# Linear attention followed by a selective-scan block, over eight images

A Trainium2 kernel in raw Bass, and a series of changes to it. Each change is traced through the code, then its result is given.

The kernel takes eight images through group normalisation and linear attention (`front`, `mid`), then through a gated selective-scan layer (`tail`, the scan in `unit`, `back`). Each engine runs its own chains, whose `yield` numbers place every step among the four `side()` calls of each of the eight scan groups per batch. In `tail` one PSUM bank, `F2`, holds in turn the convolution, the gate, the time-step projection, an exponential and the `wBC` projection; a softplus of the time step is built from `rl`, `ab`, that exponential, `lnu` and the rounding correction `cor`. `delta` and `bc` go through DRAM scratch so that the sync engine can broadcast them back into `dlt`, `Bs` and `Cs`. All order between engines comes from named semaphores, most of them raised once per batch or per group and awaited at counts such as `b + 1`; the helper `wait` issues nothing for a constant count of zero or less.

## The inputs

The reference program's inputs, by name, type and shape:

~~~text
x: float32 [8, 128, 16, 16]
L0_conv_sin: float32 [256, 16]
L0_conv_cos: float32 [256, 16]
L0_conv_w_qkvo: float32 [512, 128]
L0_conv_b_qkvo: float32 [512]
L0_conv_w_lepe: float32 [128, 1, 5, 5]
L0_conv_b_lepe: float32 [128]
L0_conv_w_proj: float32 [128, 128]
L0_conv_b_proj: float32 [128]
L1_conv_norm_w: float32 [128]
L1_conv_norm_b: float32 [128]
L1_conv_W_in: float32 [128, 32]
L1_conv_conv_w: float32 [64, 1, 4]
L1_conv_conv_b: float32 [64]
L1_conv_W_x: float32 [34, 64]
L1_conv_W_dt: float32 [64, 2]
L1_conv_b_dt: float32 [64]
L1_conv_A_log: float32 [64, 16]
L1_conv_D: float32 [64]
L1_conv_W_out: float32 [32, 64]
L1_conv_proj_w: float32 [128, 128]
L1_conv_proj_b: float32 [128]
L1_conv_skip_scale: float32 [1]
~~~

## The kernel

This version passes the check below. Parts that the changes do not touch are left out, as marked.

~~~python
from contextlib import ExitStack
import concourse.bass as bass
from concourse import mybir
F32 = mybir.dt.float32
BF16 = mybir.dt.bfloat16
ALU = mybir.AluOpType
ACT = mybir.ActivationFunctionType
AX_X = mybir.AxisListType.X
P = 128
B, C, H, W = 8, 128, 16, 16
T = H * W
HEADS, HD = 8, 16
Q, CM = 4, 32
DI, DS, DCONV, DTR = 64, 16, 4, 2
GROUPS, DD = 8, 8
KS, PAD = 5, 2
WP = W + 2 * PAD
PATCH = ((0, 0), (0, 1), (0, 3), (1, 3))
PLACES = ((0, 0), (0, 1), (1, -1), (1, 1), (2, 0), (3, -1), (3, 1), (4, 0))
ROUNDS = len(PLACES)
SHIFTS = [y * WP + x for y, x in PATCH]
GN_EPS = LN_EPS = 1e-5
LOADS = 4
def columns(widths):
    at, out = 0, {}
    for name, width in widths:
        out[name] = (at, width)
        at += width
    return out, at
# ... lines 30 to 34 left out
CC, CC_COLS = columns([("group", P), ("eps", 1), ("ident", P), ("head", P), ("headq", P), ("rot", P), ("groupsum", P),
                       ("center", P), ("mean", P), ("half", P), ("zeps", 1), ("pick", 4 * P), ("place", P),
                       ("ident32", CM)])
def block_kernel(nc, x, w0, w1, cc, out):
    with ExitStack() as ctx:
        def sb(name, shape, dt=F32):
            return ctx.enter_context(nc.sbuf_tensor(name, shape, dt))
        sems = {}
        def S(name):
            if name not in sems:
                sems[name] = ctx.enter_context(nc.semaphore(name))
            return sems[name]
        X = sb("X", [P, B, T])
# ... lines 48 to 63 left out
        vpad = sb("vpad", [P, WP * WP + SHIFTS[-1]])
        V4 = sb("V4", [P, Q, WP * WP])
        t1, t2 = sb("t1", [P, 2, T]), sb("t2", [P, 2, T])
        QKR = [sb(f"QKR_{j}", [P, 2, T]) for j in range(2)]
        lz, zS = sb("lz", [P, T]), [sb(f"zS_{j}", [P, T]) for j in range(2)]
        KVT, KVM = sb("KVT", [P, 4, P]), [sb(f"KVM_{j}", [P, P]) for j in range(2)]
        u1, u2, u3 = sb("u1", [P, T]), sb("u2", [P, T]), sb("u3", [P, T])
        x1sq, gi, ga, nv, lnv, rs = (sb(n, [P, w]) for n, w in (
            ("x1sq", T), ("gi", 2), ("ga", 2), ("nv", 1), ("lnv", 1), ("rs", 1)))
        xg, sq, lr, rr, xl = (sb(n, [P, T]) for n in ("xg", "sq", "lr", "rr", "xl"))
        XN = [sb(f"XN_{j}", [P, DCONV - 1 + T]) for j in range(2)]
        XN4 = sb("XN4", [P, Q, T])
        xk = [sb(f"xk_{j}", [P, T]) for j in range(2)]
        xs = [sb(f"xs_{j}", [P, 2, T]) for j in range(2)]
        zs = [sb(f"zs_{j}", [P, 2, T]) for j in range(2)]
        ab, rl, lnu, um1, cor, dl1 = (sb(n, [P, 2 * T]) for n in ("ab", "rl", "lnu", "um1", "cor", "dl1"))
        delta = sb("delta", [P, 2 * T])
        du = [sb(f"du_{j}", [P, 2 * T]) for j in range(2)]
        dlt = [sb(f"dlt_{k}", [P, 4, T]) for k in range(LOADS)]
        bc = sb("bc", [2 * 2 * DS, 2 * T])
        Bs = [sb(f"Bs_{j}", [P, 2, 2 * T]) for j in range(2)]
        Cs = [sb(f"Cs_{j}", [P, 2, 2 * T]) for j in range(2)]
        dec = [sb(f"dec_{j}", [P, 4, T]) for j in range(4)]
        hst = [sb(f"hst_{j}", [P, 4 * T]) for j in range(4)]
        y2 = sb("y2", [P, 2, T])
        sq2, lr2, rr2, xl2 = (sb(n, [P, T]) for n in ("sq2", "lr2", "rr2", "xl2"))
        F0, F1, F2, Y = (ctx.enter_context(nc.psum_tensor(n, [P, 512], F32)) for n in ("F0", "F1", "F2", "Y"))
        DU = ctx.enter_context(nc.psum_tensor("DU", [P, 2, 2, 2 * T], F32))
        def flat(ap):
            return ap.rearrange("p a t -> p (a t)")
        def wt(name, i=0, n=None, rows=P):
            for tile, table in ((W0s, W0), (W1s, W1), (CCs, CC)):
                if name in table:
                    a, w = table[name]
                    n = w if n is None else n
                    return tile[0:rows, a + i:a + i + n]
        def wait(eng, name, count):
            if not isinstance(count, int) or count > 0:
                eng.wait_ge(S(name), count)
        def begin(chain, b, j, at=0):
            steps = chain(b, j)
            return [steps, at + next(steps, IDLE), at]
        def segment(works, s):
            for work in works:
                while work[1] == s:
                    work[1] = work[2] + next(work[0], IDLE)
        def periods(eng, chains, start, unit, finish):
            weights, front, mid, tail, back = chains
            def run(works, last):
                for s in range(last):
                    segment(works, s)
# ... lines 115 to 139 left out
        SIDES = 4
        SEGMENTS = SIDES * GROUPS
        IDLE = 100 * SEGMENTS
        PROLOGUE = ((18, 48, 88), (48, 88), (90,), (29,))
        LAG = 1
        LEAD = 2
        v_dram = nc.dram_tensor("v_scratch", [P, WP * WP + SHIFTS[-1]], F32).ap()
        xn_dram = nc.dram_tensor("xn_scratch", [P, DCONV - 1 + T], F32).ap()
        delta_dram = nc.dram_tensor("delta_scratch", [2, DI, 2, 2 * T], F32).ap()
        bc_dram = nc.dram_tensor("bc_scratch", [2, DS, 2 * 2 * T], F32).ap()
# ... lines 150 to 153 left out
        def _(sp):
            sp.dma_start(X[:, 0:1, :], x_dram[:, 0:1, :]).then_inc(S("x0_loaded"), 16)
            cc_first = CC["ident"][0]
            sp.dma_start(CCs[:, 0:cc_first], cc[:, 0:cc_first]).then_inc(S("group_loaded"), 16)
            cc_split = CC["pick"][0]
            sp.dma_start(CCs[:, cc_first:cc_split], cc[:, cc_first:cc_split]).then_inc(S("cc_loaded"), 16)
            sp.dma_start(X[:, 1:, :], x_dram[:, 1:, :]).then_inc(S("x_loaded"), 16)
            sp.dma_start(CCs[:, cc_split:], cc[:, cc_split:]).then_inc(S("w1_loaded"), 16)
            sp.dma_start(W1s[:], w1).then_inc(S("w1_loaded"), 16)
            def front(b, j):
                yield 11
                sp.wait_ge(S("vpad_ready"), b + 1)
                sp.dma_start(v_dram, vpad[:]).then_inc(S("v_out"), 16)
                yield 20
                sp.wait_ge(S("v_out"), 16 * (b + 1))
                for n, off in enumerate(SHIFTS):
                    sp.dma_start(V4[CM * n:CM * n + CM, :, :],
                                 v_dram[:, off:off + WP * WP].rearrange("(q c) n -> c q n", q=Q)).then_inc(
                                     S("v_shifted"), 16)
            def mid(b, j):
                yield 24
                sp.wait_ge(S("xn_ready"), b + 1)
                sp.dma_start(xn_dram, XN[j][:]).then_inc(S("xn_out"), 16)
                yield 24
                sp.wait_ge(S("xn_out"), 16 * (b + 1))
                for k in range(DCONV):
                    sp.dma_start(XN4[CM * k:CM * k + CM, :, :],
                                 xn_dram[:, k:k + T].rearrange("(q c) t -> c q t", q=Q)).then_inc(S("xn_shifted"), 16)
            def spill(b, j):
                sp.wait_ge(S("delta_ready"), b + 1)
                wait(sp, "decay_ready", GROUPS * (b - 1))
                for half in range(2):
                    sp.dma_start(delta_dram[j, :, half, :], delta[DI * half:DI * half + DI, :]).then_inc(
                        S("delta_out"), 16)
            def tail(b, j):
                first = isinstance(b, int) and b == 0
                yield 9
                sp.wait_ge(S("bc_ready"), b + 1)
                sp.dma_start(bc_dram.rearrange("w s (h n) -> h (w s) n", h=2), bc[:]).then_inc(S("bc_out"), 16)
                if first:
                    yield 9
                    spill(b, j)
                yield 11
                sp.wait_ge(S("bc_out"), 16 * (b + 1))
                for which, copies in enumerate((Bs[j], Cs[j])):
                    sp.dma_start(flat(copies[:]), bc_dram[which].unsqueeze(1).broadcast_to(
                        [DS, DD, 2 * 2 * T])).then_inc(S("bc_copied"), 16)
                if not first:
                    yield 14
                    spill(b, j)
            def back(b, j):
                yield 31
                sp.wait_ge(S("f2_read"), b + 2)
                sp.dma_start(out_dram[:, bass.ds(b, 1), :], X[:, bass.ds(b, 1), :]).then_inc(S("stored"), 16)
            def load_delta(b, j, g):
                if g == 0:
                    sp.wait_ge(S("delta_out"), 16 * 2 * (b + 1))
                wait(sp, "decay_ready", GROUPS * b + g - LOADS + 1)
                rows = delta_dram[j, DD * g:DD * g + DD].rearrange("d h n -> d (h n)")
                sp.dma_start(flat(dlt[g % LOADS][:]), rows.unsqueeze(0).broadcast_to([DS, DD, 4 * T])).then_inc(
                    S(f"delta_copied_{g % LOADS}"), 16)
            def start():
                for g in range(LOADS):
                    load_delta(0, 0, g)
            def unit(b, j, g, side, more):
                side()
                side()
                if g + LOADS < GROUPS:
                    load_delta(b, j, g + LOADS)
                elif more:
                    load_delta(b + 1, 1 - j, g + LOADS - GROUPS)
                side()
                side()
            def weights(b, j):
                yield from ()
            periods(sp, (weights, front, mid, tail, back), start, unit, lambda: None)
            sp.wait_ge(S("stored"), 16 * B)
        @block.tensor
        def _(pe):
            mm = nc.tensor.matmul
            def setup():
                pe.wait_ge(S("group_loaded"), 16)
                averages(0, 0, 1, F0)
                pe.wait_ge(S("cc_loaded"), 16)
                pe.wait_ge(S("wqkvo_loaded"), 16)
            def averages(k, lo, hi, bank):
                pe.wait_ge(S("gin_ready"), k + 1)
                mm(bank[:, 0:2 * (hi - lo)], wt("group"), gin[:, lo:hi, :].rearrange("p b s -> p (b s)"),
                   start=True, stop=True).then_inc(S("gavg_done"), 1)
# ... lines 243 to 255 left out
            def front(b, j):
# ... lines 257 to 273 left out
                pe.wait_ge(S("kk_ready"), b + 1)
                mm(F0[:], wt("rot"), flat(QK[:]), start=True, stop=True).then_inc(S("rot_done"), 1)
                yield 20
                pe.wait_ge(S("mk_ready"), b + 1)
# ... lines 278 to 322 left out
            def quarters(half):
                return XN4[:].rearrange("p (a h) t -> p a h t", h=2)[:, :, half, :]
            def tail(b, j):
                yield 4
                pe.wait_ge(S("xn_shifted"), 16 * DCONV * (b + 1))
                wait(pe, "bc_ready", b)
                wait(pe, "f2_read", max(1, b - 1) if isinstance(b, int) else b - 1)
                for half in range(2):
                    last = mm(F2[DI * half:DI * half + DI, :], wtap[:], quarters(half), start=True, stop=True)
                last.then_inc(S("xp_done"), 1)
                yield 5
                pe.wait_ge(S("xs_ready"), b + 1)
                for kg in range(2):
                    for i in range(Q):
                        half, qq = divmod(i, 2)
                        last = mm(F2[CM * i:CM * i + CM, T * kg:T * kg + T], wt("wz", CM * kg, CM),
                                  XN4[:, 2 * qq + half, :], start=True, stop=True)
                last.then_inc(S("z_done"), 1)
                yield 6
                pe.wait_ge(S("zs_ready"), b + 1)
                mm(F2[:], wdt[:], flat(xs[j][:]), start=True, stop=True).then_inc(S("dt_done"), 1)
                yield 8
                pe.wait_ge(S("lnu_ready"), b + 1)
                pe.wait_ge(S("cor_ready"), b + 1)
                mm(F2[0:2 * 2 * DS, :], wt("wBC"), flat(xs[j][:]), start=True, stop=True).then_inc(S("bc_done"), 1)
            def back(b, j):
                yield 16
                pe.wait_ge(S("y2_ready"), b + 1)
                pe.wait_ge(S("xk_ready"), b + 1)
                pe.wait_ge(S("f2_read"), b + 1)
                pe.wait_ge(S("bc_ready"), min(b + 3, B) if isinstance(b, int) else b + 3)
                for kg in range(2):
                    mm(F2[:, 0:T], cwout[:, kg, :], y2[:, kg, :], start=(kg == 0), stop=False)
                mm(F2[:, 0:T], wt("center"), xk[j][:], start=False, stop=True).then_inc(S("xc2_done"), 1)
                yield 24
                pe.wait_ge(S("sq2_ready"), b + 1)
                mm(F2[:, T:2 * T], wt("mean"), sq2[:], start=True, stop=True).then_inc(S("var2_done"), 1)
                yield 28
                pe.wait_ge(S("xl2_ready"), b + 1)
                mm(F2[:, 0:T], wt("pw"), xl2[:], start=True, stop=True).then_inc(S("proj2_done"), 1)
            def broadcast_du(u, j, g):
                wait(pe, "h_ready", u - 1)
                kg, s4 = divmod(g, 4)
                for half in range(2):
                    p0 = DI * half + CM * kg
                    last = mm(DU[:, g % 2, half, :], wt("pick", P * s4, P)[p0:p0 + CM], du[j][p0:p0 + CM, :],
                              start=True, stop=True)
                last.then_inc(S("du_bc"), 1)
            def collect(b, j, g):
                pe.wait_ge(S("hc_ready"), GROUPS * b + g + 1)
                if g == 0:
                    wait(pe, "y2_ready", b)
# ... lines 375 to 384 left out
            def start():
                pe.wait_ge(S("du_ready"), 1)
                broadcast_du(0, 0, 0)
            def unit(b, j, g, side, more):
                u = GROUPS * b + g
                side()
                if g + 1 < GROUPS:
                    broadcast_du(u + 1, j, g + 1)
                elif more:
                    pe.wait_ge(S("du_ready"), b + 2)
                    broadcast_du(u + 1, 1 - j, 0)
                side()
                side()
                if g >= LAG:
                    collect(b, j, g - LAG)
                elif not isinstance(b, int) or b > 0:
                    collect(b - 1, 1 - j, GROUPS + g - LAG)
                side()
            def finish():
                for g in range(GROUPS - LAG, GROUPS):
                    collect(B - 1, 1, g)
# ... lines 406 to 408 left out
        def _(act):
# ... lines 410 to 413 left out
            def setup():
                nc.scalar.preload_act_table_set("natural_log_exp_and_others")
                act.wait_ge(S("group_loaded"), 16)
                deviations(0, 0, 1)
                act.wait_ge(S("cc_loaded"), 16)
                act.wait_ge(S("wqkvo_loaded"), 16)
                act.wait_ge(S("vpad_zero"), 1)
                act.wait_ge(S("borders_zero"), 6)
            def deviations(k, lo, hi):
                act.wait_ge(S("gnv_ready"), k + 1)
                af(gln[:, lo:hi, :], gnv[:, lo:hi, :], ACT.Ln, bias=wt("eps"), scale=-1.0).then_inc(S("gln_ready"), 1)
                act.wait_ge(S("gln_ready"), k + 1)
                af(grs[:, lo:hi, :], gln[:, lo:hi, :], ACT.Exp, scale=-0.5).then_inc(S("grs_ready"), 1)
            def front(b, j):
                yield 2
                act.wait_ge(S("qk_done"), b + 1)
                for i in range(2):
                    bias, src = wt("bqkvo", i, 1), F0[:, T * i:T * i + T]
                    af(e_qk[:, i, :], src, ACT.Exp, bias=bias)
                    af(r_qk[:, i, :], src, ACT.Relu, bias=bias).then_inc(S("qk_act"), 1)
                yield 8
                act.wait_ge(S("q_ready"), b + 1)
                af(Mq[:], wt("headq"), ACT.Copy, scale=qsum[:]).then_inc(S("mq_ready"), 1)
                yield 10
                act.wait_ge(S("vo_done"), b + 1)
                wait(act, "lepe_done", b)
                af(vpad[:, 0:WP * WP].rearrange("p (h w) -> p h w", h=WP)[:, PAD:PAD + H, PAD:PAD + W],
                   F0[:, 0:T].rearrange("p (h w) -> p h w", h=H),
                   ACT.Identity, bias=wt("bqkvo", 2, 1)).then_inc(S("vpad_ready"), 1)
                yield 10
                af(vS[:], F0[:, 0:T], ACT.Identity, bias=wt("bqkvo", 2, 1))
                yield 10
                wait(act, "u3_ready", b - 1)
                af(oS[j][:], F0[:, T:2 * T], ACT.Identity, bias=wt("bqkvo", 3, 1)).then_inc(S("o_ready"), 1)
                yield 14
                act.wait_ge(S("nmx_ready"), b + 1)
                af(Ex[:], F0[:, 0:T], ACT.Exp, bias=nmx[:], accum_out=sumE[:]).then_inc(S("exp_eff"), 1)
                yield 17
                act.wait_ge(S("kk_ready"), b + 1)
                af(Mk[:], wt("head"), ACT.Copy, scale=ksum[:]).then_inc(S("mk_ready"), 1)
                yield 20
                act.wait_ge(S("den_done"), b + 1)
                wait(act, "u1_ready", b - 1)
                af(lz[:], F0[:, 0:T], ACT.Ln, bias=wt("zeps")).then_inc(S("lz_ready"), 1)
                yield 28
                act.wait_ge(S("lz_ready"), b + 1)
                af(zS[j][:], lz[:], ACT.Exp, scale=-1.0).then_inc(S("zS_ready"), 1)
                yield 28
                act.wait_ge(S("kvT_done"), b + 1)
                nc.scalar.copy(flat(KVT[:]), F0[:]).then_inc(S("kvT_ready"), 1)
            def mid(b, j):
                yield 13
                act.wait_ge(S("x1_ready"), b + 1)
                af(x1sq[:].unsqueeze(1), X[:, bass.ds(b, 1), :], ACT.Square, accum_out=gi[:, 1:2]).then_inc(
                    S("gi_ready"), 1)
                yield 16
                act.wait_ge(S("nv_ready"), b + 1)
                af(lnv[:], nv[:], ACT.Ln, bias=wt("eps"), scale=-1.0).then_inc(S("lnv_ready"), 1)
                yield 16
                act.wait_ge(S("lnv_ready"), b + 1)
                af(rs[:], lnv[:], ACT.Exp, scale=-0.5).then_inc(S("rs_ready"), 1)
                yield 18
                act.wait_ge(S("xc_done"), b + 1)
                af(sq[:], F1[:, 0:T], ACT.Square).then_inc(S("sq_ready"), 1)
                yield 20
                act.wait_ge(S("var_done"), b + 1)
                af(lr[:], F1[:, T:2 * T], ACT.Ln, bias=wt("eps")).then_inc(S("lr_ready"), 1)
                yield 20
                act.wait_ge(S("lr_ready"), b + 1)
                af(rr[:], lr[:], ACT.Exp, scale=-0.5).then_inc(S("rr_ready"), 1)
                yield 23
                act.wait_ge(S("xl_ready"), b + 1)
                wait(act, "z_done", b)
                wait(act, "xk_ready", b - 1)
                af(XN[j][:, DCONV - 1:], xl[:], ACT.Identity, bias=wt("lnb")).then_inc(S("xn_ready"), 1)
            def tail(b, j):
                yield 4
                act.wait_ge(S("xp_done"), b + 1)
                wait(act, "y_summed", GROUPS * (b - 1))
                af(flat(xs[j][:]), F2[:], ACT.Silu, bias=wt("convb")).then_inc(S("xs_ready"), 1)
                act.wait_ge(S("z_done"), b + 1)
                wait(act, "y2_ready", b - 1)
                af(flat(zs[j][:]), F2[:], ACT.Silu).then_inc(S("zs_ready"), 1)
                nc.scalar.preload_act_table_set("natural_log_exp_and_others")
                yield 4
                act.wait_ge(S("dt_done"), b + 1)
                wait(act, "delta_ready", b)
                af(rl[:], F2[:], ACT.Relu, bias=wt("bdt"))
                af(ab[:], F2[:], ACT.Abs, bias=wt("bdt")).then_inc(S("abs_ready"), 1)
                yield 4
                act.wait_ge(S("abs_ready"), b + 1)
                af(F2[:], ab[:], ACT.Exp, scale=-1.0).then_inc(S("em_ready"), 1)
                yield 5
                act.wait_ge(S("em_ready"), b + 1)
                wait(act, "cor_ready", b)
                af(um1[:], F2[:], ACT.Identity, bias=1.0)
                yield 5
                wait(act, "dl1_ready", b)
                af(lnu[:], F2[:], ACT.Ln, bias=1.0).then_inc(S("lnu_ready"), 1)
                yield 8
                act.wait_ge(S("bc_done"), b + 1)
                wait(act, "bc_copied", 16 * 2 * b)
                wait(act, "hc_ready", GROUPS * (b - 1))
                nc.scalar.copy(bc[:], F2[0:2 * 2 * DS, :]).then_inc(S("bc_ready"), 1)
                yield 16
                wait(act, "xc2_done", b - 1)
                af(xk[j][:], XN[j][:, DCONV - 1:], ACT.Copy, scale=wt("skip")).then_inc(S("xk_ready"), 1)
            def back(b, j):
                yield 23
                act.wait_ge(S("xc2_done"), b + 1)
                af(sq2[:], F2[:, 0:T], ACT.Square).then_inc(S("sq2_ready"), 1)
                yield 25
                act.wait_ge(S("var2_done"), b + 1)
                af(lr2[:], F2[:, T:2 * T], ACT.Ln, bias=wt("eps")).then_inc(S("lr2_ready"), 1)
                yield 25
                act.wait_ge(S("lr2_ready"), b + 1)
                af(rr2[:], lr2[:], ACT.Exp, scale=-0.5).then_inc(S("rr2_ready"), 1)
            def decay(b, g):
                wait(act, "h_ready", GROUPS * b + g - 3)
                act.wait_ge(S(f"delta_copied_{g % LOADS}"), 16 * (GROUPS // LOADS * b + g // LOADS + 1))
                af(dec[g % 4][:, :, 1:T], dlt[g % LOADS][:, :, 1:T], ACT.Exp, scale=negA[:, g:g + 1]).then_inc(
                    S("decay_ready"), 1)
            def start():
                act.wait_ge(S("negA_ready"), 1)
                for g in range(LEAD):
                    decay(0, g)
            def unit(b, j, g, side, more):
                side()
                side()
                if g + LEAD < GROUPS:
                    decay(b, g + LEAD)
                elif more:
                    decay(b + 1, g + LEAD - GROUPS)
                side()
                side()
            def weights(b, j):
                yield 10
                deviations(1, 1, B)
                yield 23
                act.wait_ge(S("w0_loaded"), 16)
                act.wait_ge(S("w1_loaded"), 32)
                af(negA0[:], wt("alog"), ACT.Exp).then_inc(S("expA"), 1)
            setup()
            periods(act, (weights, front, mid, tail, back), start, unit, lambda: None)
        @block.gpsimd
        def _(pool):
# ... lines 560 to 563 left out
            for tile in dec:
                nc.gpsimd.memset(tile[:, :, 0:1], 0.0).then_inc(S("borders_zero"), 1)
            pool.wait_ge(S("w0_loaded"), 16)
            def front(b, j):
                yield 20
                pool.wait_ge(S("kk_ready"), b + 1)
                tt(t1[:], QK[:], wt("cos").unsqueeze(1).broadcast_to([P, 2, T]), ALU.mult).then_inc(S("t1_ready"), 1)
                yield 22
                pool.wait_ge(S("t1_ready"), b + 1)
                pool.wait_ge(S("t2_ready"), b + 1)
                wait(pool, "res_done", b - 1)
                tt(QKR[j][:], t1[:], t2[:], ALU.add).then_inc(S("rope_ready"), 1)
            def mid(b, j):
                yield 10
                pool.wait_ge(S("u2_ready"), b + 1)
                pool.wait_ge(S("o_ready"), b + 1)
                tt(u3[:], u2[:], oS[j][:], ALU.mult).then_inc(S("u3_ready"), 1)
            def tail(b, j):
                yield 8
                pool.wait_ge(S("cor_ready"), b + 1)
                pool.wait_ge(S("lnu_ready"), b + 1)
                tt(dl1[:], lnu[:], cor[:], ALU.subtract).then_inc(S("dl1_ready"), 1)
                yield 12
                pool.wait_ge(S("dl1_ready"), b + 1)
                wait(pool, "delta_out", 16 * 2 * b)
                tt(delta[:], dl1[:], rl[:], ALU.add).then_inc(S("delta_ready"), 1)
                pool.wait_ge(S("delta_ready"), b + 1)
                wait(pool, "du_bc", GROUPS * (b - 1))
                tt(du[j][:], delta[:], flat(xs[j][:]), ALU.mult).then_inc(S("du_ready"), 1)
            def back(b, j):
                yield from ()
            def unit(b, j, g, side, more):
                side()
                side()
                u = GROUPS * b + g
                pool.wait_ge(S("h_ready"), u + 1)
                if g == 0:
                    pool.wait_ge(S("bc_copied"), 16 * 2 * (b + 1))
                tt(hst[g % 4][:], hst[g % 4][:], flat(Cs[j][:]), ALU.mult).then_inc(S("hc_ready"), 1)
                side()
                side()
            def weights(b, j):
                yield from ()
            periods(pool, (weights, front, mid, tail, back), lambda: None, unit, lambda: None)
        @block.vector
        def _(dve):
            v = nc.vector
            def setup():
                statistics(0, 0, 1, F0)
                dve.wait_ge(S("cc_loaded"), 16)
                dve.wait_ge(S("borders_zero"), 6)
            def statistics(k, lo, hi, bank):
# ... lines 616 to 622 left out
                means = gmv[:, lo:hi, 0:1]
                v.tensor_tensor(gsq[:, lo:hi, :], means, means, ALU.mult).then_inc(S("gsq_ready"), 1)
                v.tensor_copy(gin[:, lo:hi, 0:1], means)
                dve.wait_ge(S("gsq_ready"), 2 * k + 1)
                v.tensor_tensor(gin[:, lo:hi, 1:2], gsq[:, lo:hi, :], gmv[:, lo:hi, 1:2], ALU.add).then_inc(
                    S("gin_ready"), 1)
                dve.wait_ge(S("gavg_done"), k + 1)
# ... lines 630 to 632 left out
                averages = gavg[:, lo:hi, 0:1]
                v.tensor_tensor(gsq[:, lo:hi, :], averages, averages, ALU.mult).then_inc(S("gsq_ready"), 1)
                dve.wait_ge(S("gsq_ready"), 2 * k + 2)
                v.tensor_tensor(gnv[:, lo:hi, :], gsq[:, lo:hi, :], gavg[:, lo:hi, 1:2], ALU.subtract).then_inc(
                    S("gnv_ready"), 1)
            def weights(b, j):
# ... lines 639 to 646 left out
                v.tensor_tensor(wtap[:], wt("wxp"), wt("convw"), ALU.mult)
                v.tensor_scalar(dsel[:].rearrange("p a m -> p (a m)"), wt("ident"), wt("D"), None, ALU.mult).then_inc(
                    S("weights_ready"), 1)
                yield 24
                dve.wait_ge(S("wprod_done"), 1)
                v.tensor_tensor(wdt[:], F2[:, 0:P], wt("half"), ALU.mult)
                v.tensor_copy(flat(cwout[:]), F2[:, T:2 * T])
                v.tensor_tensor(bout[:], F2[:, P:P + 1], wt("pb"), ALU.add).then_inc(S("f2_read"), 1)
                yield 24
                dve.wait_ge(S("expA"), 1)
                v.tensor_scalar(negA[:], negA0[:], -1.0, None, ALU.mult).then_inc(S("negA_ready"), 1)
            def front(b, j):
                yield 1
                dve.wait_ge(S("grs_ready"), 1 if isinstance(b, int) and b == 0 else 2)
                wait(dve, "vo_done", b)
                v.tensor_scalar(xg0[:].unsqueeze(1), X[:, bass.ds(b, 1), :], gavg[:, bass.ds(b, 1), 0:1],
                                grs[:, bass.ds(b, 1), :], ALU.subtract, ALU.mult).then_inc(S("xg0_ready"), 1)
                yield 5
                dve.wait_ge(S("qk_act"), 2 * b + 2)
                v.scalar_tensor_tensor(out=QK[:, 0, :], in0=e_qk[:, 0, :], scalar=1.0, in1=r_qk[:, 0, :],
                                       op0=ALU.min, op1=ALU.add, accum_out=qsum[:]).then_inc(S("q_ready"), 1)
                yield 5
                v.scalar_tensor_tensor(out=kraw[:], in0=e_qk[:, 1, :], scalar=1.0, in1=r_qk[:, 1, :],
                                       op0=ALU.min, op1=ALU.add).then_inc(S("k_ready"), 1)
                yield 14
                dve.wait_ge(S("eff_done"), b + 1)
# ... lines 673 to 679 left out
                v.scalar_tensor_tensor(out=QK[:, 1, :], in0=Ex[:], scalar=rE[:], in1=kraw[:],
                                       op0=ALU.mult, op1=ALU.mult, accum_out=ksum[:]).then_inc(S("kk_ready"), 1)
                yield 20
                dve.wait_ge(S("w0_loaded"), 16)
                dve.wait_ge(S("rot_done"), b + 1)
                v.tensor_tensor(t2[:], F0[:].rearrange("p (a t) -> p a t", a=2),
                                wt("sin").unsqueeze(1).broadcast_to([P, 2, T]), ALU.mult).then_inc(S("t2_ready"), 1)
                yield 31
                dve.wait_ge(S("kv_done"), b + 1)
                wait(dve, "res_done", b - 1)
                v.tensor_tensor(KVM[j][:], F0[:, 0:P], wt("head"), ALU.mult).then_inc(S("kvm_ready"), 1)
            def mid(b, j):
                yield 10
                dve.wait_ge(S("res_done"), b + 1)
                dve.wait_ge(S("zS_ready"), b + 1)
                v.tensor_tensor(u1[:], F1[:, T:2 * T], zS[j][:], ALU.mult).then_inc(S("u1_ready"), 1)
                yield 11
                dve.wait_ge(S("lepe_done"), b + 1)
                dve.wait_ge(S("u1_ready"), b + 1)
                v.scalar_tensor_tensor(out=u2[:], in0=F1[:, 0:T], scalar=wt("blepe"), in1=u1[:],
                                       op0=ALU.add, op1=ALU.add).then_inc(S("u2_ready"), 1)
                yield 14
                dve.wait_ge(S("proj_done"), b + 1)
                xb = X[:, bass.ds(b, 1), :]
                v.scalar_tensor_tensor(out=xb, in0=F1[:, 0:T].unsqueeze(1), scalar=wt("bproj"), in1=xb,
                                       op0=ALU.add, op1=ALU.add, accum_out=gi[:, 0:1]).then_inc(S("x1_ready"), 1)
                yield 17
                dve.wait_ge(S("g2_done"), b + 1)
                v.tensor_copy(ga[:], F1[:, T:T + 2]).then_inc(S("ga_ready"), 1)
                yield 17
                dve.wait_ge(S("ga_ready"), b + 1)
                v.scalar_tensor_tensor(out=nv[:], in0=ga[:, 0:1], scalar=ga[:, 0:1], in1=ga[:, 1:2],
                                       op0=ALU.mult, op1=ALU.subtract).then_inc(S("nv_ready"), 1)
                yield 19
                dve.wait_ge(S("rs_ready"), b + 1)
                wait(dve, "xc_done", b)
                v.tensor_scalar(xg[:].unsqueeze(1), X[:, bass.ds(b, 1), :], ga[:, 0:1], rs[:], ALU.subtract,
                                ALU.mult).then_inc(S("xg_ready"), 1)
                yield 22
                dve.wait_ge(S("rr_ready"), b + 1)
                v.scalar_tensor_tensor(out=xl[:], in0=F1[:, 0:T], scalar=wt("lnw"), in1=rr[:],
                                       op0=ALU.mult, op1=ALU.mult).then_inc(S("xl_ready"), 1)
            def tail(b, j):
                yield 6
                dve.wait_ge(S("lnu_ready"), b + 1)
                wait(dve, "dl1_ready", b)
                v.scalar_tensor_tensor(out=cor[:], in0=um1[:], scalar=1.0, in1=F2[:],
                                       op0=ALU.subtract, op1=ALU.subtract).then_inc(S("cor_ready"), 1)
            def back(b, j):
                yield 4
                dve.wait_ge(S("y_summed"), GROUPS * (b + 1))
                v.tensor_tensor(flat(y2[:]), Y[:], flat(zs[j][:]), ALU.mult).then_inc(S("y2_ready"), 1)
                yield 27
                dve.wait_ge(S("rr2_ready"), b + 1)
                v.scalar_tensor_tensor(out=xl2[:], in0=F2[:, 0:T], scalar=wt("lnw"), in1=rr2[:],
                                       op0=ALU.mult, op1=ALU.mult).then_inc(S("xl2_ready"), 1)
                yield 31
                dve.wait_ge(S("proj2_done"), b + 1)
                xb = X[:, bass.ds(b, 1), :]
                v.scalar_tensor_tensor(out=xb, in0=F2[:, 0:T].unsqueeze(1), scalar=bout[:], in1=xb,
                                       op0=ALU.add, op1=ALU.add).then_inc(S("f2_read"), 1)
            def unit(b, j, g, side, more):
                u = GROUPS * b + g
                steps = flat(DU[:, g % 2])
                dve.wait_ge(S("du_bc"), u + 1)
                if g == 0:
                    dve.wait_ge(S("bc_copied"), 16 * 2 * (b + 1))
                v.tensor_tensor(steps, steps, flat(Bs[j][:]), ALU.mult).then_inc(S("b_ready"), 1)
                side()
                side()
                dve.wait_ge(S("b_ready"), u + 1)
                dve.wait_ge(S("decay_ready"), u + 1)
                wait(dve, "y_summed", u - 3)
                v.tensor_tensor_scan(hst[g % 4][:], flat(dec[g % 4][:]), steps, 0.0,
                                     ALU.mult, ALU.add).then_inc(S("h_ready"), 1)
                side()
                side()
            setup()
            periods(dve, (weights, front, mid, tail, back), lambda: None, unit, lambda: None)
def kernel(**inputs):
# ... lines 760 to 764 left out
    def pack(table, cols, named):
        out = np.zeros((P, cols), f)
        for name, block in named.items():
            start, width = table[name]
            out[:block.shape[0], start:start + width] = block.reshape(block.shape[0], width)
        return out
    def col(v):
        return v.reshape(-1, 1)
# ... lines 773 to 781 left out
    w0 = pack(W0, W0_COLS, {
# ... lines 783 to 785 left out
        "cos": np.tile(a["L0_conv_cos"].T, (HEADS, 1)), "sin": np.tile(a["L0_conv_sin"].T, (HEADS, 1))})
# ... lines 787 to 799 left out
    w1 = pack(W1, W1_COLS, {
        "lnw": col(a["L1_conv_norm_w"]), "lnb": col(a["L1_conv_norm_b"]), "wxp": np.tile(W_in[:DI].T, (DCONV, 1)),
# ... lines 802 to 830 left out
    for name, v in (("x", a["x"]), ("w0", w0), ("w1", w1), ("cc", cc)):
        arrays[name] = np.ascontiguousarray(v)
        args.append(nc.dram_tensor(name, v.shape, mybir.dt.from_np(v.dtype), kind="ExternalInput").ap())
    out = nc.dram_tensor("out", (B, C, H, W), F32, kind="ExternalOutput").ap()
# ... lines 835 to 838 left out
~~~

## The check

Each version is built for the chip and then run in the instruction-level simulator with its race detector on. The run must end, and the outputs must be finite and agree with the reference within bounds. A version can fail by a data race (a PSUM bank conflict among them), a semaphore race, a deadlock, NaN or inf, wrong values, a read of memory that it has not written, or a refusal by the build. The simulator fills memory that was never written with NaN and refuses most reads of bytes that still belong to an earlier tile.

## Change 1, to the kernel above

~~~diff
--- before.py
+++ after.py
@@ -76,7 +76,7 @@
         xk = [sb(f"xk_{j}", [P, T]) for j in range(2)]
         xs = [sb(f"xs_{j}", [P, 2, T]) for j in range(2)]
         zs = [sb(f"zs_{j}", [P, 2, T]) for j in range(2)]
-        ab, rl, lnu, um1, cor, dl1 = (sb(n, [P, 2 * T]) for n in ("ab", "rl", "lnu", "um1", "cor", "dl1"))
+        ab, rl, em, lnu, um1, cor, dl1 = (sb(n, [P, 2 * T]) for n in ("ab", "rl", "em", "lnu", "um1", "cor", "dl1"))
         delta = sb("delta", [P, 2 * T])
         du = [sb(f"du_{j}", [P, 2 * T]) for j in range(2)]
         dlt = [sb(f"dlt_{k}", [P, 4, T]) for k in range(LOADS)]
@@ -341,9 +341,8 @@
                 yield 6
                 pe.wait_ge(S("zs_ready"), b + 1)
                 mm(F2[:], wdt[:], flat(xs[j][:]), start=True, stop=True).then_inc(S("dt_done"), 1)
-                yield 8
-                pe.wait_ge(S("lnu_ready"), b + 1)
-                pe.wait_ge(S("cor_ready"), b + 1)
+                yield 7
+                pe.wait_ge(S("abs_ready"), b + 1)
                 mm(F2[0:2 * 2 * DS, :], wt("wBC"), flat(xs[j][:]), start=True, stop=True).then_inc(S("bc_done"), 1)
             def back(b, j):
                 yield 16
@@ -502,15 +501,13 @@
                 af(ab[:], F2[:], ACT.Abs, bias=wt("bdt")).then_inc(S("abs_ready"), 1)
                 yield 4
                 act.wait_ge(S("abs_ready"), b + 1)
-                af(F2[:], ab[:], ACT.Exp, scale=-1.0).then_inc(S("em_ready"), 1)
+                wait(act, "cor_ready", b)
+                af(em[:], ab[:], ACT.Exp, scale=-1.0).then_inc(S("em_ready"), 1)
                 yield 5
                 act.wait_ge(S("em_ready"), b + 1)
-                wait(act, "cor_ready", b)
-                af(um1[:], F2[:], ACT.Identity, bias=1.0)
-                yield 5
                 wait(act, "dl1_ready", b)
-                af(lnu[:], F2[:], ACT.Ln, bias=1.0).then_inc(S("lnu_ready"), 1)
-                yield 8
+                af(lnu[:], em[:], ACT.Ln, bias=1.0).then_inc(S("lnu_ready"), 1)
+                yield 6
                 act.wait_ge(S("bc_done"), b + 1)
                 wait(act, "bc_copied", 16 * 2 * b)
                 wait(act, "hc_ready", GROUPS * (b - 1))
@@ -580,6 +577,8 @@
                 tt(u3[:], u2[:], oS[j][:], ALU.mult).then_inc(S("u3_ready"), 1)
             def tail(b, j):
                 yield 8
+                pool.wait_ge(S("um1_ready"), b + 1)
+                tt(cor[:], um1[:], em[:], ALU.subtract).then_inc(S("cor_ready"), 1)
                 pool.wait_ge(S("cor_ready"), b + 1)
                 pool.wait_ge(S("lnu_ready"), b + 1)
                 tt(dl1[:], lnu[:], cor[:], ALU.subtract).then_inc(S("dl1_ready"), 1)
@@ -720,11 +719,10 @@
                 v.scalar_tensor_tensor(out=xl[:], in0=F1[:, 0:T], scalar=wt("lnw"), in1=rr[:],
                                        op0=ALU.mult, op1=ALU.mult).then_inc(S("xl_ready"), 1)
             def tail(b, j):
-                yield 6
-                dve.wait_ge(S("lnu_ready"), b + 1)
-                wait(dve, "dl1_ready", b)
-                v.scalar_tensor_tensor(out=cor[:], in0=um1[:], scalar=1.0, in1=F2[:],
-                                       op0=ALU.subtract, op1=ALU.subtract).then_inc(S("cor_ready"), 1)
+                yield 5
+                dve.wait_ge(S("em_ready"), b + 1)
+                wait(dve, "cor_ready", b)
+                v.tensor_scalar(um1[:], em[:], 1.0, -1.0, ALU.add, ALU.add).then_inc(S("um1_ready"), 1)
             def back(b, j):
                 yield 4
                 dve.wait_ge(S("y_summed"), GROUPS * (b + 1))
~~~

The change writes the exponential into a new SBUF buffer `em` instead of `F2`, computes `um1` on the vector engine and `cor` on GpSimd, and issues the `wBC` matmul after `abs_ready`. Two things are to be checked: whether every read of the old `F2` contents is complete once `abs_ready` is reached, and whether `em` and `um1` are rewritten only after all their readers have finished.

Batch b's `dt` matmul fills `F2`. Two scalar-engine instructions read it: `af(rl[:], F2[:], ACT.Relu, bias=wt("bdt"))` and, behind it, the `ACT.Abs` that carries `abs_ready`. The Trainium skill's PSUM page calls that engine's queue strict FIFO, so at count b + 1 both reads are done. The `Exp` now goes from `ab` to `em`, `Ln` reads `em`, and `cor` reads `um1` and `em`. Nothing else in `tail` touches `F2` between the `dt` matmul and the `wBC` matmul, and the copy into `bc` waits for `bc_done`.

`em` has three readers: `Ln`, the vector engine's `um1` and GpSimd's `cor`. Batch b's `Exp` follows `wait(act, "cor_ready", b)`, so `cor` of batch b - 1 is complete; that `cor` had waited for `um1_ready` at b, so `um1` is too. `Ln` of b - 1 stands ahead of batch b's `Abs` on the scalar queue, and the `Exp` waits for that `Abs`. `um1` has one reader, `cor`, and `wait(dve, "cor_ready", b)` precedes its rewrite.

Verdict: it passes the check.

Result: the version passed the check.

## Change 2, to the kernel above

This one passes the check and is taken as given; a later change starts from it.

~~~diff
--- before.py
+++ after.py
@@ -179,28 +179,21 @@
                 for k in range(DCONV):
                     sp.dma_start(XN4[CM * k:CM * k + CM, :, :],
                                  xn_dram[:, k:k + T].rearrange("(q c) t -> c q t", q=Q)).then_inc(S("xn_shifted"), 16)
-            def spill(b, j):
+            def tail(b, j):
+                yield 9
+                sp.wait_ge(S("bc_ready"), b + 1)
+                sp.dma_start(bc_dram.rearrange("w s (h n) -> h (w s) n", h=2), bc[:]).then_inc(S("bc_out"), 16)
+                yield 11
+                sp.wait_ge(S("bc_out"), 16 * (b + 1))
+                for which, copies in enumerate((Bs[j], Cs[j])):
+                    sp.dma_start(flat(copies[:]), bc_dram[which].unsqueeze(1).broadcast_to(
+                        [DS, DD, 2 * 2 * T])).then_inc(S("bc_copied"), 16)
+                yield 14
                 sp.wait_ge(S("delta_ready"), b + 1)
                 wait(sp, "decay_ready", GROUPS * (b - 1))
                 for half in range(2):
                     sp.dma_start(delta_dram[j, :, half, :], delta[DI * half:DI * half + DI, :]).then_inc(
                         S("delta_out"), 16)
-            def tail(b, j):
-                first = isinstance(b, int) and b == 0
-                yield 9
-                sp.wait_ge(S("bc_ready"), b + 1)
-                sp.dma_start(bc_dram.rearrange("w s (h n) -> h (w s) n", h=2), bc[:]).then_inc(S("bc_out"), 16)
-                if first:
-                    yield 9
-                    spill(b, j)
-                yield 11
-                sp.wait_ge(S("bc_out"), 16 * (b + 1))
-                for which, copies in enumerate((Bs[j], Cs[j])):
-                    sp.dma_start(flat(copies[:]), bc_dram[which].unsqueeze(1).broadcast_to(
-                        [DS, DD, 2 * 2 * T])).then_inc(S("bc_copied"), 16)
-                if not first:
-                    yield 14
-                    spill(b, j)
             def back(b, j):
                 yield 31
                 sp.wait_ge(S("f2_read"), b + 2)
@@ -506,7 +499,7 @@
                 yield 5
                 act.wait_ge(S("em_ready"), b + 1)
                 wait(act, "cor_ready", b)
-                af(um1[:], F2[:], ACT.Identity, bias=1.0)
+                af(um1[:], F2[:], ACT.Identity, bias=1.0).then_inc(S("um1_ready"), 1)
                 yield 5
                 wait(act, "dl1_ready", b)
                 af(lnu[:], F2[:], ACT.Ln, bias=1.0).then_inc(S("lnu_ready"), 1)
~~~

## Change 3, on top of change 2

~~~diff
--- before.py
+++ after.py
@@ -714,7 +714,7 @@
                                        op0=ALU.mult, op1=ALU.mult).then_inc(S("xl_ready"), 1)
             def tail(b, j):
                 yield 6
-                dve.wait_ge(S("lnu_ready"), b + 1)
+                dve.wait_ge(S("um1_ready"), b + 1)
                 wait(dve, "dl1_ready", b)
                 v.scalar_tensor_tensor(out=cor[:], in0=um1[:], scalar=1.0, in1=F2[:],
                                        op0=ALU.subtract, op1=ALU.subtract).then_inc(S("cor_ready"), 1)
~~~

The change makes the vector engine's `cor` instruction wait for `um1_ready` in place of `lnu_ready`. Two things are to be checked: whether `um1_ready` at `b + 1` guarantees that both `um1` and the exponential in `F2` are complete, and whether `cor` and the scalar engine's `Ln` can read `F2` without order between them while the `wBC` matmul still waits for both.

Step 5 on the scalar engine waits for `em_ready` at b + 1, so the `Exp` into `F2` is complete before `af(um1[:], F2[:], ACT.Identity, bias=1.0).then_inc(S("um1_ready"), 1)` starts. That increment fires on the instruction's completion. At `um1_ready` b + 1 both `um1` and the exponential are therefore in place, and the first place holds.

Behind the `Identity` the scalar engine issues `af(lnu[:], F2[:], ACT.Ln, bias=1.0)`. The vector engine's `cor` has `in1=F2[:]` and now waits for `um1_ready`; at batch 0 the `dl1_ready` waits on both engines have count 0 and vanish. One increment thus frees `cor` just as `Ln` comes up, and neither waits for the other.

`F2` is `[P, 512]` of 4 bytes: one 2 KiB bank across all four quadrants. The Trainium skill's PSUM page says that two engines on one bank and quadrant at once collide, reads against reads included, with wrong data. The `wBC` matmul's waits on `lnu_ready` and `cor_ready` hold back the next writer and put no order between the two readers.

Verdict: it fails with a data race.

Result: the version failed with a data race.

~~~text
PsumBankConflict: PSUM bank conflict (core 0): DVE READ(F2) and the earlier Activation READ(F2) both use PSUM bank 2, partitions 0-31, and nothing orders them: the earlier instruction is Activation instruction #51 and engine DVE is only synchronized with Activation instructions through #50. Two engines may not access one 2048-byte PSUM bank within the same 32-partition quadrant at the same time, reads included and whether or not their bytes overlap (here partitions 0-127 on Activation and 0-127 on DVE): the bank is one single-ported RAM per partition and the hardware does not arbitrate. On trn2 the NEFF runs to completion and NRT reports TRAINIUM_NC_ERROR_TYPE_PSUM_COLLISION (NRT_EXEC_COMPLETED_WITH_ERR, code 1004), a colliding read can return corrupted data and a colliding Activation or DVE write is mostly dropped; measured for every pairing of a PE write, an Activation read or write and a DVE read or write in one block, clean across quadrants and across banks. Order the two with a semaphore wait, or put them on different banks. (neuron-cc's scheduler fences such pairs, in a pass concourse does not run; Tile serializes the accesses to each PSUM bank.)
[cut]
~~~

## Change 4, to the kernel above

~~~diff
--- before.py
+++ after.py
@@ -579,17 +579,7 @@
                 pool.wait_ge(S("o_ready"), b + 1)
                 tt(u3[:], u2[:], oS[j][:], ALU.mult).then_inc(S("u3_ready"), 1)
             def tail(b, j):
-                yield 8
-                pool.wait_ge(S("cor_ready"), b + 1)
-                pool.wait_ge(S("lnu_ready"), b + 1)
-                tt(dl1[:], lnu[:], cor[:], ALU.subtract).then_inc(S("dl1_ready"), 1)
-                yield 12
-                pool.wait_ge(S("dl1_ready"), b + 1)
-                wait(pool, "delta_out", 16 * 2 * b)
-                tt(delta[:], dl1[:], rl[:], ALU.add).then_inc(S("delta_ready"), 1)
-                pool.wait_ge(S("delta_ready"), b + 1)
-                wait(pool, "du_bc", GROUPS * (b - 1))
-                tt(du[j][:], delta[:], flat(xs[j][:]), ALU.mult).then_inc(S("du_ready"), 1)
+                yield from ()
             def back(b, j):
                 yield from ()
             def unit(b, j, g, side, more):
@@ -725,6 +715,17 @@
                 wait(dve, "dl1_ready", b)
                 v.scalar_tensor_tensor(out=cor[:], in0=um1[:], scalar=1.0, in1=F2[:],
                                        op0=ALU.subtract, op1=ALU.subtract).then_inc(S("cor_ready"), 1)
+                yield 8
+                dve.wait_ge(S("cor_ready"), b + 1)
+                v.tensor_tensor(dl1[:], lnu[:], cor[:], ALU.subtract).then_inc(S("dl1_ready"), 1)
+                yield 10
+                dve.wait_ge(S("dl1_ready"), b + 1)
+                wait(dve, "delta_out", 16 * 2 * b)
+                v.tensor_tensor(delta[:], dl1[:], rl[:], ALU.add).then_inc(S("delta_ready"), 1)
+                yield 13
+                dve.wait_ge(S("delta_ready"), b + 1)
+                wait(dve, "du_bc", GROUPS * (b - 1))
+                v.tensor_tensor(du[j][:], delta[:], flat(xs[j][:]), ALU.mult).then_inc(S("du_ready"), 1)
             def back(b, j):
                 yield 4
                 dve.wait_ge(S("y_summed"), GROUPS * (b + 1))
~~~

The change moves the instructions that compute `dl1`, `delta` and `du` from GpSimd to the vector engine, at steps 8, 10 and 13 of its `tail`. Two things are to be checked: whether the vector engine's earlier wait on `lnu_ready` covers the read of `lnu` by `dl1`, and whether its new waits on `delta_out` and `du_bc` can always be met by the engines that raise them.

Step 6 of the vector engine's `tail` runs `dve.wait_ge(S("lnu_ready"), b + 1)`; `dl1` follows at step 8 of the same generator. Batch b's `Ln` is therefore complete when `dl1` reads `lnu`. `rl` is covered as well, since its `Relu` stands ahead of that `Ln` on the scalar queue, strict FIFO by the Trainium skill's PSUM page. `lnu` is rewritten behind `wait(act, "dl1_ready", b)`, still one increment per batch.

`delta` waits for `delta_out` at 32b, two transfers of 16 for each earlier batch. `spill` of batch b - 1 needs `delta_ready` at b, raised by the previous `tail`, and `decay_ready` at 8(b - 2); neither rests on batch b. `du` waits for `du_bc` at 8(b - 1). The `lnu_ready` already held descends from `xs[j]`, written behind `wait(act, "y_summed", GROUPS * (b - 1))`, the count at which `back` finds batch b - 2's `Y` whole. That needs all its scans, each behind its own `du_bc`. At batch 0 the counts are 0 and -8, and `wait` issues nothing.

Verdict: it passes the check.

Result: the version passed the check.
